# A change to a kernel

A Trainium2 kernel in raw Bass. Each change is traced through the code before it is run; then its result is given, and at the end why.

## The inputs

From the reference program:

~~~python
kernel_name = 'mk_xattn_ffn_d1_seqx_r2_6bf6b0'
~~~

The reference program's inputs, by name, type and shape:

~~~text
x: float32 [32, 512, 512]
ctx_1024: float32 [32, 512, 512]
L0_ffn_W_exp: float32 [512, 2048]
L0_ffn_b_exp: float32 [2048]
L0_ffn_up_weights: float32 [11, 1024, 2, 2]
L0_ffn_up_bias: float32 [2048]
L0_ffn_down_weights: float32 [11, 1024, 2, 2]
L0_ffn_W_con: float32 [2048, 512]
L0_ffn_b_con: float32 [512]
L0_ffn_down_bias: float32 [512]
~~~

## The kernel

This version passes the check below. Parts that the changes do not touch are left out, as marked.

~~~python
import concourse.bass as bass
from concourse import mybir
from contextlib import ExitStack
def xattn_ffn_program(nc, x_in, ctx_in, w_exp, b_exp, up_w, up_bias, down_w, w_con, b_con, down_bias, out):
    f32 = mybir.dt.float32
    f32r = mybir.dt.float32r
    i32 = mybir.dt.int32
    ALU = mybir.AluOpType
    ACT = mybir.ActivationFunctionType
    P = 128
    B, S, D = x_in.shape
    H = w_exp.shape[1]
    KD = D // P
    KH = H // P
    LOW = 7
    HIGH = up_w.shape[0] - LOW
    PAIRS = KH // 2
    E = P // KH
    R = P // E
    G = 4
    Q = 32
    J = 4
    T = B * S // (J * P)
    STEPS_PER_BATCH = S // (Q * J)
    DECAY = 0.9
    EPS = 1e-5
    U = T // 2
# ... lines 28 to 31 left out
    NX = 16
# ... lines 33 to 46 left out
    def token_rows(a):
        return a.rearrange("b s d -> (b s) d").rearrange("(g t j i) d -> g t i j d", g=G, t=T, j=J, i=Q)
    x_rows, ctx_rows, out_rows = token_rows(x_in), token_rows(ctx_in), token_rows(out)
    w1_dram = nc.dram_tensor("w1_products", (PER, P, 4 * P), f32, kind="Internal").ap()
    up_dram = nc.dram_tensor("up_low_folded", (KH, P, D), f32, kind="Internal").ap()
    w2_dram = nc.dram_tensor("w2_split", (NP, P, 2, 2, D), f32, kind="Internal").ap()
    es = ExitStack()
    with es:
        def sb(name, shape, dt=f32, stack=es):
            return stack.enter_context(nc.sbuf_tensor(name, shape, dt))
        def sem(name):
            return es.enter_context(nc.semaphore(name))
        fold = ExitStack()
        wexp = sb("wexp", [P, KD, H], stack=fold)
        WT = sb("WT", [P, KH, D], stack=fold)
        wcon = sb("wcon", [P, KH, D], stack=fold)
        Z = sb("Z", [P, KH, D], stack=fold)
        HX = sb("HX", [P, 2, R, P], stack=fold)
        LX = sb("LX", [P, 2, KH, P], stack=fold)
        half = sb("half", [P, KH * P // 2], stack=fold)
        sel = sb("sel", [P, HIGH + 2, 2, P], stack=fold)
        fold.close()
        over = ExitStack()
        W1f = sb("W1f", [P, KH, KD, P], stack=over)
        sb("gap_wt", [P, 32 * P], stack=over)
        csrc_a = sb("csrc_a", [P, 32 * P], f32r, stack=over)
        csrc_b = sb("csrc_b", [P, 32 * P], f32r, stack=over)
        sb("gap_wcon", [P, 80 * P], stack=over)
        parts_up = sb("parts_up", [P, 8 * P], f32r, stack=over)
        sb("gap_hx", [P, 60 * P], stack=over)
        sel_parts = sb("sel_parts", [P, 2, 2, P], f32r, stack=over)
        top_sel = sb("top_sel", [P, 4, 2, P], f32r, stack=over)
        stmp = sb("stmp", [P, 2, 4, 2 * P], stack=over)
        over.close()
        sums = ExitStack()
# ... lines 82 to 90 stand in the diff
        ghi = sb("ghi", [P, 2, 4, J * P], f32r)
        glo = sb("glo", [P, 2, 4, J * P], f32r)
        raw = sb("raw", [P, 2, KD, J * P])
        w1r = sb("w1r", [P, RING, 2, 2 * P], f32r)
        w2r = sb("w2r", [P, 2, 2, 2, D], f32r)
        g32 = sb("g32", [P, 4, J * P])
        st = sb("st", [P, 3, J * P])
        sb("gap_steady", [P, D])
        xop = sb("xop", [P, NM, 2, 2, J * P], f32r)
        xs1 = sb("x1", [P, 2 * J, D])
        neg_ident = sb("neg_ident", [P, P], f32r)
        sb("gap_sel", [P, D - P])
        xs = [sb("x0", [P, 2 * J, D]), xs1]
        kv = sb("kv", [P, J, D])
        kvT = sb("kvT", [P, D // Q, Q])
        decay = sb("decay", [P, D])
        bias_row = sb("bias_row", [P, D])
        ident = sb("ident", [P, P])
        scr = sb("scr", [P, 8 * P])
        carry = sb("carry", [P, D // Q])
        keep = sb("keep", [P, T + 1], i32)
# ... lines 112 to 124 left out
        same_e = scr[:, 128:128 + E]
# ... lines 126 to 131 left out
        bias_tmp = kvT[:, :, :].rearrange("p b i -> p (b i)")
        gelu_even = scr[:, 576:576 + KH]
        rank_matrix = scr[:, 768:768 + P]
        def rank_major(a):
            return a.rearrange("p (e r) -> p r e", e=E)
        def flat(a):
            return a.rearrange("p a b -> p (a b)")
        low_src = [flat(Z[:, 0:8, :]), flat(wcon[:, 8:16, :])]
        low_parts = [csrc_a[:, :], csrc_b[:, :]]
        low_rows = [a.rearrange("k (s n) -> k s n", s=2)
                    for a in (Z[0:KH, 8, 0:4 * P], flat(LX[:, 1, 0:4, :])[0:KH])]
        low_lanes = [flat(a)[0:KH, 0:6 * P].rearrange("k (n m) -> k n m", m=P)
                     for a in (Z[:, 14:16, :], wcon[:, 0:2, :])]
        top_src = [flat(Z[:, 10:12, :]), flat(WT[:, 8:10, :])]
        top_parts = [parts_up[:, :], csrc_a[:, 8 * P:16 * P]]
        top_choice = flat(HX[:, 0, 0:8, :]).rearrange("p (o b m) -> p o b m", o=4, b=2)
        part_choice = flat(HX[:, 0, 8:12, :]).rearrange("p (s b m) -> p s b m", s=2, b=2)
# ... lines 149 to 157 left out
        bias_loaded = sem("bias_loaded")
        wexp_loaded = [sem(f"wexp_loaded{c}") for c in range(4)]
# ... lines 160 to 165 left out
        ident_ready = sem("ident_ready")
        sel_zero = sem("sel_zero")
        sel_ready = sem("sel_ready")
        const_ready = sem("const_ready")
        const_base = sem("const_base")
        neg_ready = sem("neg_ready")
        mask_ready = sem("mask_ready")
        sel_rounded = sem("sel_rounded")
        parts_zeroed = [sem("parts_up_zeroed"), sem("parts_dn_zeroed")]
# ... lines 175 to 178 left out
        low_matrix_ready = sem("low_matrix_ready")
# ... lines 180 to 189 left out
        fold_made = sem("fold_made")
# ... lines 191 to 199 left out
        top_zeroed = sem("top_zeroed")
        top_sel_ready = sem("top_sel_ready")
        sel_padded = sem("sel_padded")
        lanes_ready = sem("lanes_ready")
        up_stored = sem("up_stored")
# ... lines 205 to 215 left out
        carry_saved = sem("carry_saved")
# ... lines 217 to 243 left out
        def moved_by(u):
            return u * (MOVES * NX)
        def turned_by(t, j):
            return (t - 2) * J + j
        def wait(eng, semaphore, value):
            if isinstance(value, int) and value <= 0:
                return
            eng.wait_ge(semaphore, value)
        block = es.enter_context(nc.Block())
        def supers(eng, body):
# ... lines 254 to 261 stand in the diff
        FOLD += [("tokens", i, "act") for i in range(2)]
        FOLD += [("high_dn", r, "act") for r in range(R - 3, R)]
        FOLD += [("tokens", i, "act") for i in range(2, J)]
        FOLD += [("turn_low", q, "act") for q in range(KH // 4)]
        FOLD += [("back", k, "act") for k in range(10)]
        FOLD += [("tokens", i, "act") for i in range(J, J + 2)]
        FOLD += [("back", k, "act") for k in range(10, KH)]
        FOLD += [("tokens", i, "act") for i in range(J + 2, 2 * J)]
        FOLD += [("low_dn", k, "split" if k % 2 else "act") for k in range(KH)]
        kept_count, kept_so_far = [], {"act": 0, "dve": 0}
        for _, _, who in FOLD:
# ... lines 273 to 275 left out
        def wait_kept(eng, kind, i):
            who, count = kept_count[fold_at(kind, i)]
            eng.wait_ge(fold_kept[who], count)
        def fold_at(kind, i):
            return [(a, b) for a, b, _ in FOLD].index((kind, i))
# ... lines 281 to 285 left out
        LOWS = LOW - 1
        WHOLE = range(2)
        PARTED = range(LOWS - 2, LOWS)
        PARTS = len(PARTED) + 1
        PLAIN = range(len(WHOLE), PARTED[0])
        def low_part(dn, stage, lane):
            rows, off, n = src_place(stage)
            return low_parts[dn][lane:lane + rows, off:off + n].rearrange("q (b x) -> q b x", b=2)
# ... lines 294 to 296 left out
        def parts_zero(dn):
            first, last = src_place(PARTED[0])[1], sum(src_place(PARTED[-1])[1:])
            return low_parts[dn][:, first:last].bitcast(f32)
        def spreads(dn, stage):
            return dn * (LOWS + HIGH) + stage + 1
        SPREAD_ORDER = (list(range(LOWS + HIGH)), [*range(PARTED[0]), *range(LOWS, LOWS + HIGH), *PARTED])
        def spread_count(dn, stage):
            return dn * (LOWS + HIGH) + SPREAD_ORDER[dn].index(stage) + 1
        UP_DONE = LOWS + HIGH
        ALL_DONE = 2 * UP_DONE
        def path_stage(eng, cur, prev, coef, stage):
            lanes, outer = coef.shape[0], coef.shape[1]
            return eng.tensor_tensor(out=cur.rearrange("p (o a l) -> p o a l", o=outer, a=2),
                                     in0=prev.rearrange("p (o l) -> p o l", o=outer).unsqueeze(2)
                                     .to_broadcast([lanes, outer, 2, 1 << stage]), in1=coef, op=ALU.mult)
        def top_part(dn, lane):
            return top_parts[dn][lane:lane + 4].rearrange("q (b x) -> q b x", b=2)
        def top_whole(dn):
            return top_src[dn][0:4].rearrange("q (x b) -> q b x", b=2)
        TOP_PLACE = ((4, 0, 1, 2), (0, 1, 2, 3))
        TOPS = len(TOP_PLACE[0])
        TOP_FREED = (None, PARTED[0] - 1, PARTED[0], LOWS - 1)
        def w1_columns(w, r):
            return w[:, :, :, r * E:(r + 1) * E].rearrange("p k c e -> p c k e")
        Zd = Z[:, :, :].rearrange("p a b -> p (a b)").rearrange("p (c h) -> p c h", c=KD)
        def kept(kind, i, bank):
            whole = bank[:, :]
# ... lines 324 to 330 stand in the diff
                return HX[:, 1, 4 * i:4 * i + 4, :].rearrange("p a b -> p (a b)"), whole
            if kind == "high_dn":
                return Zd[:, :, :].rearrange("p c (k r e) -> p c k r e", k=KH, r=R)[:, :, :, i, :],\
                    whole.rearrange("p (c k e) -> p c k e", c=KD, e=E)
            if kind == "turn_low":
                return LX[:, 1, 4 * i:4 * i + 4, :].rearrange("p a b -> p (a b)"), whole
            if kind == "tokens":
                return raw[:, i // J, :, :].rearrange("p c (g j i) -> p c g j i", g=G, j=J)[:, :, :, i % J, :],\
                    whole.rearrange("p (c g i) -> p c g i", c=KD, g=G)
            assert kind == "back"
            return wcon[:, i, :], whole
# ... lines 342 to 351 left out
        def w2_space_free(eng, i):
            slot, use = W2_USE[i]
            if use:
                eng.wait_ge(w2_stored[slot], use * NX)
            elif slot in W2_W1F:
                eng.wait_ge(w1_lo, NG * (W2_W1F[slot] % NP + 1))
            elif slot == W2_APART:
                eng.wait_ge(w1_lo, NG)
            elif slot == 5:
                eng.wait_ge(w1_lo, NG * (NP - 1))
            elif slot == 12:
                eng.wait_ge(w1_lo, NG * NP)
        def wait_w2_stored(eng, k):
            slot, use = W2_USE[W2_ORDER.index(k)]
            eng.wait_ge(w2_stored[slot], (use + 1) * NX)
# ... lines 367 to 378 left out
                return W1f[:, p, :, :].rearrange("p (m c) n -> p m (c n)", m=2)
            if g == 1:
                return W1f[:, p + NP, 2:4, :].rearrange("p (m c) n -> p m (c n)", m=1)
            return stmp[:, n % 2, :, :]
        def ctx_rows_of(h):
            return raw[:, 1, :, :] if h else kv[:, :, :]
        def x_source(m):
            h, c = ((0, 0), (0, 2), (0, 0), (0, 0), (1, 0), (1, 2), (0, 2))[m]
            return raw[:, h, c:c + 2, :]
        def by_token(a):
# ... lines 389 to 398 stand in the diff
                  .then_inc(low_loaded[dn], NX)
        LOW_LOADS = 1 + LOWS - len(WHOLE)
        def load_top(eng, weights, dn):
            eng.dma_start(top_src[dn][0:4], weights[LOW - 1].rearrange("(o n) a b -> o (n a b)", o=4))\
               .then_inc(top_loaded[dn], NX)
        def load_high(eng, weights, dn):
            for b in range(HIGH):
                rows, off, n = src_place(b)
                top = KH >> (b + 1)
                src = weights[LOW + b].rearrange("(i l e n) x y -> i e l (n x y)", i=top, e=E, n=R)
                dst = high_src[dn][0:rows, off:off + n].rearrange("q (l n) -> q l n", l=1 << b)
                for i in range(top):
                    eng.dma_start(dst[i * E:(i + 1) * E], src[i]).then_inc(high_loaded[dn], NX)
        def store_last_row(eng, j, groups):
            end = U - 1
            eng.wait_ge(yb_out, end * (NP * J) + ((NP - 1) * J + j + 1))
            eng.dma_start(out_rows[groups, end * 2 + 1, :, j, :],
                          xs[end % 2][Q * groups.start:Q * groups.stop, J + j, :]).then_inc(out_stored, NX)
        turned_out = kv[:, :, :].rearrange("p j d -> p (j d)").rearrange("p (c q n) -> p c q n", q=G, n=P)
        def move_xT(eng, h, q, moved):
            for g in range(G):
                eng.dma_start(raw[Q * q:Q * q + Q, h, :, g * P:(g + 1) * P],
                              turned_out[Q * g:Q * g + Q, :, q, :]).then_inc(moved, NX)
        @block.sync
        def _(sp):
            def load_tokens(dst, h, rows, t, loaded):
                for j in range(J):
                    sp.dma_start(dst[:, J * h + j, :], rows[:, t, :, j, :]).then_inc(loaded, NX)
            wexp_src = w_exp.rearrange("(c p) h -> p c h", p=P)
# ... lines 428 to 433 stand in the diff
            load_high(sp, up_w, 0)
            load_tokens(xs[0], 0, x_rows, 0, x_loaded[0])
            load_tokens(xs[0], 1, x_rows, 1, x_loaded[1])
# ... lines 437 to 443 stand in the diff
            for q in range(4):
                cols = slice(q * R * D // 4, (q + 1) * R * D // 4)
                sp.dma_start(flat(Z[:, :, :])[:, cols], up_src[:, cols]).then_inc(z_loaded[q], NX)
            load_tokens(raw[:, 1, :, :], 0, ctx_rows, 1, ctx_loaded[1])
            wcon_src = w_con.rearrange("(k e r) d -> (k e) (r d)", e=E, r=R)
            sp.wait_ge(coef_spread, spread_count(1, LOWS - 1))
            for part in range(2):
                cols = slice(part * R * D // 2, (part + 1) * R * D // 2)
                sp.dma_start(flat(wcon[:, :, :])[:, cols], wcon_src[:, cols]).then_inc(wcon_loaded[part], NX)
            def load_w1(n, slot):
# ... lines 454 to 551 left out
                        sp.wait_ge(d_done, u * (NP * 2 * J) + p * (2 * J))
                        load_w2((p + 1) % NP, first)
            supers(sp, body)
            end = U - 1
            for j in range(J):
                store_last_row(sp, j, slice(0, G // 2))
            sp.wait_ge(out_stored, end * (2 * J * NX) + 2 * J * NX)
            sp.wait_ge(last_stored, J * NX)
        @block.gpsimd
        def _(pool):
            nc.gpsimd.memset(ident[:, :], 0.0).then_inc(ident_zero, 1)
# ... lines 563 to 569 stand in the diff
                    v = a[0:rows, bit, :].rearrange("q (a b) -> q a b", b=1 << stage)
                    nc.gpsimd.affine_select(out=v, in_=v, compare_op=ALU.not_equal, fill=1.0, base=bit,
                                            pattern=[[-1, P >> stage], [0, 1 << stage]], channel_multiplier=2)\
                        .then_inc(sel_ready, 1)
            def choose_high(b):
                top = KH >> (b + 1)
                for bit in range(2):
                    v = sel[0:E * top, b, bit, :].rearrange("q (i t l e) -> q i t l e", t=2, l=1 << b, e=E)[:, :, bit]
                    nc.gpsimd.affine_select(out=v, in_=v, compare_op=ALU.not_equal, fill=1.0, base=0,
                                            pattern=[[-E, top], [0, 1 << b], [-1, E]], channel_multiplier=1)\
# ... lines 580 to 586 stand in the diff
            for bit in range(2):
# ... lines 588 to 597 stand in the diff
            nc.gpsimd.memset(neg_half[:, :], -0.5).then_inc(neg_ready, 1)
            nc.gpsimd.memset(eps[:, :], EPS).then_inc(neg_ready, 1)
            pool.wait_ge(bias_loaded, 4 * NX)
            nc.gpsimd.tensor_tensor(out=bias_row[:, :], in0=bias_row[:, :], in1=bias_tmp, op=ALU.add)\
                .then_inc(bias_row_ready, 1)
            pool.wait_ge(fold_made, fold_at("low_up", KH - 1) + 1)
            nc.gpsimd.memset(top_parts[1].bitcast(f32), 0.0).then_inc(top_zeroed, 1)
            def high_matrix(dn):
                pool.wait_ge(path_product, ALL_DONE if dn else UP_DONE)
                pool.wait_ge(mask_ready, 1)
                if dn:
                    pool.wait_ge(coef_spread, ALL_DONE)
                nc.gpsimd.tensor_tensor(
                    out=HX[:, dn, :, :].rearrange("p r (k e) -> p r k e", e=E),
                    in0=high_full.rearrange("p (r k) -> p r k", r=R).unsqueeze(3).to_broadcast([P, R, KH, E]),
                    in1=same_e.unsqueeze(1).unsqueeze(1).to_broadcast([P, R, KH, E]), op=ALU.mult)\
# ... lines 614 to 628 left out
            def add_bias(t, h, x, js=range(J)):
                for j in js:
                    pool.wait_ge(xn_ready, t * J + (j + 1))
                    nc.gpsimd.tensor_tensor(out=x[:, J * h + j, :], in0=x[:, J * h + j, :], in1=bias_row[:, :],
# ... lines 633 to 653 left out
            pool.wait_ge(low_matrix_ready, 2)
# ... lines 655 to 691 left out
            def body(u, x):
                for h in range(2):
                    rstd_rows(u * 2 + h)
                    rstd_gated(u * 2 + h)
                    add_bias(u * 2 + h, h, x)
            for u in range(1, U):
                body(u, xs[u % 2])
            end = U - 1
            pool.wait_ge(ya_out, U * J)
            for j in range(J):
# ... lines 702 to 708 stand in the diff
            def fold_step(kind, i):
                n = fold_at(kind, i)
                bank = ps_f[n % 3]
                if kind == "low_dn":
                    act.wait_ge(fold_made, n + 1)
                    w2_space_free(act, i)
                    act.activation(w2_slot(i)[:, 0, :], bank[:, :], ACT.Copy).then_inc(hi_split, 1)
                    if i % 2:
                        act.wait_ge(hi_taken, i // 2 + 1)
                        act.activation(w2_slot(i - 1)[:, 1, :], ps_f[(n - 1) % 3][:, :], ACT.Copy)\
                           .then_inc(fold_kept["act"], 1)
                elif FOLD[n][2] == "act":
                    act.wait_ge(fold_made, n + 1)
                    act.activation(*kept(kind, i, bank), ACT.Copy).then_inc(fold_kept["act"], 1)
            def square(u, h):
                act.wait_ge(ctx_loaded[h], (u + 1) * (J * NX))
                act.activation(ctx_rows_of(h), ctx_rows_of(h), ACT.Square).then_inc(squared, 1)
            def coefs_hi(dn, stage):
                act.wait_ge(low_loaded[dn], LOW_LOADS * NX)
                act.wait_ge(parts_zeroed[dn], 1)
                act.activation(low_part(dn, stage, 0), low_whole(dn, stage), ACT.Copy).then_inc(coef_hi, 1)
            def weights_hi(n, groups=range(NG)):
# ... lines 731 to 735 left out
                for g in groups:
# ... lines 737 to 740 left out
                    act.activation(w1_stage(n, g)[:, :, 0, :], w1_group(n, g), ACT.Copy).then_inc(w1_hi, 1)
            def tokens_hi(u, m, first):
# ... lines 743 to 750 left out
                    if first:
                        wait_kept(act, "tokens", 2 * J - 1)
                    else:
                        act.wait_ge(xT_moved[1], moved_by(u))
                else:
                    act.wait_ge(xsum_ready, u * 4 + {3: 1, 4: 2, 2: 3, 6: 4}[m])
                act.activation(xop[:, XPOS[m], 0, :, :], x_source(m), ACT.Copy).then_inc(xhi_ready, 1)
            def top_hi(dn):
                act.wait_ge(top_loaded[dn], NX)
                act.wait_ge(top_zeroed, dn + 1)
# ... lines 761 to 780 stand in the diff
            act.wait_ge(path_product, UP_DONE)
            act.wait_ge(mask_ready, 1)
            for e in range(E):
                last = act.activation(HX[:, 0, :, :].rearrange("p r (k e) -> p r k e", e=E)[:, :, :, e],
                                      high_full.rearrange("p (r k) -> p r k", r=R), ACT.Copy, scale=same_e[:, e:e + 1])
            last.then_inc(high_matrix_ready, 1)
            for r in range(R):
                fold_step("high_up", r)
                if r == 6:
                    square(0, 1)
                    act.wait_ge(coef_spread, ALL_DONE)
                    act.activation(neg_ident[:, :], ident[:, :], ACT.Copy, scale=-1.0).then_inc(neg_ident_ready, 1)
                if r == 13:
                    act.wait_ge(bcol_turned, 1)
                    act.activation(bcol, ps[4][:, 256:256 + 2 * KH], ACT.Copy).then_inc(bcol_kept, 1)
# ... lines 796 to 800 left out
            act.activation(yb, ps[4][:, 256:256 + KH], ACT.Copy).then_inc(yb_kept, 1)
            act.wait_ge(high_matrix_ready, 2)
            act.activation(rank_matrix.rearrange("p (r e) -> p r e", e=E), rank_major(ident[:, :]), ACT.Copy)\
# ... lines 804 to 850 left out
            def body(u, par, first, last):
                def copy(p, i, bank, m):
                    act.wait_ge(m_done, u * PER + (p * NM + m + 1))
                    act.activation(st[:, i, :], bank[:, :], ACT.Copy).then_inc(copied, 1)
# ... lines 855 to 864 left out
                def round_g(p, q, n):
# ... lines 866 to 868 left out
                    act.activation(ghi[:, p % 2, q, :], g32[:, q, :], ACT.Copy).then_inc(ghi_ready, 1)
                for p in range(NP):
# ... lines 871 to 875 left out
                    if first and p == 2:
                        square(u + 1, 1)
# ... lines 878 to 885 left out
                    if first and p == 0:
# ... lines 887 to 895 left out
                        act.activation(gelu_bias[:, :], ps_yb[:, 0:KH], ACT.Copy).then_inc(gelu_bias_ready, 1)
# ... lines 897 to 906 left out
                    if first and p == 1:
                        square(u + 1, 0)
# ... lines 909 to 914 left out
                    if p == 0 and not first and not last:
                        square(u + 1, 0)
                    if p == 1 and not first and not last:
                        square(u + 1, 1)
# ... lines 919 to 925 left out
                    else:
                        gelu_direct(p, 3, p + NP)
                        gelu_summed(p, 2, p)
                        round_g(p, 2, 4)
                        round_g(p, 3, 4)
                    if ahead:
                        tokens_hi(u + 1, 5, False)
            supers(act, body)
            for j in range(J):
                store_last_row(act, j, slice(G // 2, G))
# ... lines 936 to 953 stand in the diff
                    order = "p (l a o) -> p o a l"
                if not first and stage >= PARTED[0]:
                    order = "p (o l a) -> p o a l"
                return a.rearrange(order, o=outer, a=2, l=1 << stage)
            def path_products(dn, first, stages, places, full, spare, outer):
                prev = None
                for stage in range(stages):
                    n = outer << (stage + 1)
                    cur = (full if (stages - 1 - stage) % 2 == 0 else spare)[:, 0:n]
                    bank, col = places[stage]
                    dve.wait_ge(coef_spread, spread_count(dn, first + max(stage, PARTED[0] - 1)))
# ... lines 965 to 977 left out
            def lane_rows(dn):
                dve.wait_ge(low_loaded[dn], LOW_LOADS * NX)
                for stage in WHOLE:
# ... lines 981 to 985 left out
            def coefs_lo(dn, stages=PARTED):
                for stage in stages:
                    i = stage - PARTED[0]
                    dve.wait_ge(coef_hi, dn * PARTS + i + 1)
                    nc.vector.tensor_tensor(out=low_part(dn, stage, Q), in0=low_whole(dn, stage),
                                            in1=low_part(dn, stage, 0).bitcast(f32), op=ALU.subtract)\
                        .then_inc(coef_lo, 1)
            def top_lo(dn):
                dve.wait_ge(coef_hi, dn * PARTS + PARTS)
                nc.vector.tensor_tensor(out=top_part(dn, Q), in0=top_whole(dn), in1=top_part(dn, 0).bitcast(f32),
                                        op=ALU.subtract).then_inc(coef_lo, 1)
            def low_products(dn):
                if dn:
                    dve.wait_ge(low_matrix_ready, 1)
                path_products(dn, 0, LOWS, LOW_PLACE, half[:, :], flat(LX[:, dn, :, :]), KH)
            def top_products(dn):
                dve.wait_ge(path_product, spreads(dn, LOWS - 1))
                for c, bank in enumerate(TOP_PLACE[dn]):
                    dve.wait_ge(top_spread, dn * TOPS + c + 1)
                    whole, paths = LX[:, dn, 4 * c:4 * c + 4, :], half[:, 2 * c * P:2 * (c + 1) * P]
                    coef = spread_view(ps[bank][:, :], 0, LOW - 1, KH // 4)
                    if dn:
                        last = nc.vector.tensor_tensor(
                            out=whole.rearrange("p o (r a e) -> p o a e r", r=R, a=2),
                            in0=paths.rearrange("p (o e r) -> p o e r", o=KH // 4, r=R).unsqueeze(2)
                            .to_broadcast([P, KH // 4, 2, E // 2, R]),
                            in1=coef.rearrange("p o a (e r) -> p o a e r", r=R), op=ALU.mult)
                    else:
                        last = path_stage(nc.vector, flat(whole), paths, coef, LOW - 1)
                last.then_inc(low_matrix_ready, 1)
            def high_products(dn):
                if dn:
                    dve.wait_ge(high_matrix_ready, 1)
                path_products(dn, LOWS, HIGH, HIGH_PLACE, high_full, high_half, R)
            def fold_step(kind, i):
                n = fold_at(kind, i)
                bank = ps_f[n % 3]
                if kind == "low_dn":
                    if i % 2 == 0:
                        return
                    dve.wait_ge(hi_split, i + 1)
                    nc.vector.tensor_tensor(out=w2_slot(i)[:, 1, :], in0=bank[:, :], in1=w2_slot(i)[:, 0, :].bitcast(f32),
                                            op=ALU.subtract).then_inc(fold_kept["dve"], 1)
                elif FOLD[n][2] == "dve":
                    dve.wait_ge(fold_made, n + 1)
                    nc.vector.tensor_copy(*kept(kind, i, bank)).then_inc(fold_kept["dve"], 1)
# ... lines 1032 to 1036 left out
            turned = kv[:, :, :].rearrange("p j d -> p (j d)").rearrange("p (b j i) -> p b j i", j=J, i=Q)
            def scan_chunk(t, h, j):
# ... lines 1039 to 1048 left out
                dve.wait_ge(carry_saved, n + 1)
                nc.vector.scalar_tensor_tensor(out=kvT[:, :, 0], in0=carry[:, :], scalar=DECAY, in1=kvT[:, :, 0],
# ... lines 1051 to 1053 left out
                nc.vector.tensor_tensor_scan(out=flat, data0=decay[:, :], data1=flat, initial=0.0,
                                             op0=ALU.mult, op1=ALU.add).then_inc(scanned, 1)
                dve.wait_ge(scanned, n + 1)
                if j < J - 1:
                    nc.vector.tensor_copy(carry[:, :], kvT[:, :, Q - 1]).then_inc(carry_saved, 1)
                else:
                    nc.vector.tensor_scalar(carry[:, :].bitcast(i32), kvT[:, :, Q - 1].bitcast(i32),
                                            keep[:, bass.ds(t, 1)], None, ALU.bitwise_and).then_inc(carry_saved, 1)
# ... lines 1062 to 1123 left out
            def token_sum(u, i, first=False):
                r11, r12 = raw[:, 0, 0:2, :], raw[:, 1, 0:2, :]
                r21, r22 = raw[:, 0, 2:4, :], raw[:, 1, 2:4, :]
                if i == 0:
                    if first:
                        wait_kept(dve, "tokens", 2 * J - 1)
                    else:
                        dve.wait_ge(xT_moved[1], moved_by(u))
                    dve.wait_ge(xlo_ready, u * NM + 1)
                if i in (1, 2, 3):
                    dve.wait_ge(xsum_ready, u * 4 + i)
                if i == 2:
# ... lines 1136 to 1152 stand in the diff
            lane_rows(1)
            coefs_lo(1)
            dve.wait_ge(const_ready, 2)
            dve.wait_ge(bias_row_ready, 1)
            for j in range(J):
                scan_chunk(0, 0, j)
            stats1(0, 0, xs[0], range(J))
            high_products(0)
            dve.wait_ge(mean1_ready, J)
            stats1(0, 1, xs[0], range(J), means=False)
# ... lines 1163 to 1370 left out
        def _(pe):
            pe.wait_ge(ident_ready, 1)
            def spread(dn):
# ... lines 1374 to 1381 left out
                def whole_spread(place, stage):
                    bank, col = place
                    n = 2 << stage
                    for i in range(n):
                        at = col + i * KH
                        last = nc.tensor.matmul(ps[bank][:, at:at + KH], low_lanes[dn][:, n - 2 + i, :], ident[0:KH, 0:KH],
                                                start=True, stop=True)
                    last.then_inc(coef_spread, 1)
                def parted_spread(place, stage):
                    rows, off, n = src_place(stage)
                    bank = place[0]
                    for c in range(n // 1024):
                        for bit in range(2):
                            at = off + bit * (n // 2) + c * 512
                            last = nc.tensor.matmul(ps[bank + c][:, :], sel_parts[:, stage - PARTED[0], bit, :],
# ... lines 1397 to 1399 left out
                def top(cs):
                    pe.wait_ge(top_sel_ready, 4)
                    pe.wait_ge(coef_lo, dn * PARTS + PARTS)
                    for c in cs:
                        if dn:
                            pe.wait_ge(path_product, spreads(dn, LOWS - 1))
                        elif TOP_FREED[c] is not None:
                            pe.wait_ge(path_product, spreads(dn, TOP_FREED[c]))
                        for bit in range(2):
                            last = nc.tensor.matmul(ps[TOP_PLACE[dn][c]][:, :], top_sel[:, c, bit, :],
                                                    top_parts[dn][:, bit * 512:(bit + 1) * 512],
                                                    start=(bit == 0), stop=(bit == 1))
                        last.then_inc(top_spread, 1)
                def low(stages):
                    pe.wait_ge(low_loaded[dn], LOW_LOADS * NX)
                    for stage in stages:
                        if dn:
                            pe.wait_ge(path_product, max(stage, 3) + 1)
                        if stage in WHOLE:
                            pe.wait_ge(lanes_ready, 3 * dn + 2 * stage + 1)
                            whole_spread(LOW_PLACE[stage], stage)
                        elif stage in PARTED:
                            i = stage - PARTED[0]
                            pe.wait_ge(sel_rounded, 2)
                            pe.wait_ge(coef_lo, dn * PARTS + i + 1)
                            parted_spread(LOW_PLACE[stage], stage)
                        else:
                            pe.wait_ge(sel_ready, 2 * (LOWS - stage))
                            stage_spread(low_src[dn], LOW_PLACE[stage], stage, HIGH + stage - PLAIN[0], "q (o l a b) -> q o a l b")
                def high(stages):
                    pe.wait_ge(high_loaded[dn], HIGH_LOADS * NX)
                    pe.wait_ge(sel_ready, 2 * (len(PARTED) + len(PLAIN) + HIGH))
                    if dn:
                        pe.wait_ge(path_product, UP_DONE)
                    for b in stages:
                        stage_spread(high_src[dn], HIGH_PLACE[b], b, b, "q (l o a b) -> q o a l b")
                return low, high, top
            def fold_step(kind, i):
                n = fold_at(kind, i)
                bank = ps_f[n % 3]
                if n >= 3:
                    who, count = kept_count[n - 3]
                    pe.wait_ge(fold_kept[who], count)
                if kind == "low_up":
                    nc.tensor.matmul(bank[:, :], LX[:, 0, i, :], WT[:, i, :], start=True, stop=True)\
                        .then_inc(fold_made, 1)
                    return
                if kind == "low_dn":
                    k = W2_ORDER[i]
                    wait_kept(pe, "back", k)
                    nc.tensor.matmul(bank[:, :], LX[:, 1, k, :], wcon[:, k, :], start=True, stop=True)\
                        .then_inc(fold_made, 1)
                    if i % 2:
                        pe.wait_ge(neg_ident_ready, 1)
                        pe.wait_ge(hi_split, i)
                        nc.tensor.matmul(ps_f[(n - 1) % 3][:, :], neg_ident[:, :], w2_slot(i - 1)[:, 0, :],
                                         start=False, stop=True, skip_group_check=True).then_inc(hi_taken, 1)
                    return
                if kind == "tokens":
                    pe.wait_ge(xn_ready, i + 1)
                for c in range(4):
                    o = bank[:, c * P:(c + 1) * P]
                    block_c = slice(c * P, (c + 1) * P)
                    if kind == "WT":
                        last = nc.tensor.transpose(o, wexp[:, c, i * P:(i + 1) * P], ident[:, :])
                    elif kind == "high_up":
                        last = nc.tensor.matmul(o, Z[:, i, block_c], HX[:, 0, i, :], start=True, stop=True)
                    elif kind == "turn_high":
                        last = nc.tensor.transpose(o, HX[:, 1, 4 * i + c, :], ident[:, :])
                    elif kind == "high_dn":
                        last = nc.tensor.matmul(o, wcon[:, i, block_c], HX[:, 1, i, :], start=True, stop=True)
                    elif kind == "turn_low":
                        last = nc.tensor.matmul(o, LX[:, 1, 4 * i + c, :], rank_major(ident[:, :]), start=True, stop=True)
                    elif kind == "tokens":
                        last = nc.tensor.transpose(o, kv[:, i % J, block_c], ident[:, :])
                    elif kind == "back":
                        last = nc.tensor.transpose(o, Zd[:, c, i * P:(i + 1) * P], ident[:, :])
# ... lines 1477 to 1495 stand in the diff
            spread_low_dn(range(PARTED[0]))
            spread_high_dn(range(HIGH))
            pe.wait_ge(high_matrix_ready, 1)
            for r in range(R):
                if r % 4 == 0:
                    pe.wait_ge(z_loaded[r // 4], NX)
                fold_step("high_up", r)
                if r == 3:
                    spread_low_dn(PARTED)
                if r == 9:
                    spread_top_dn((0, 1, 2, 3))
                if r == 11:
                    pe.wait_ge(path_product, ALL_DONE)
                    pe.wait_ge(bias_loaded, 4 * NX)
                    nc.tensor.transpose(ps[4][:, 256:256 + 2 * KH], bias_rows, ident[0:2 * KH, 0:2 * KH])\
# ... lines 1511 to 1528 left out
            pe.wait_ge(low_matrix_ready, 2)
# ... lines 1530 to 1683 left out
~~~

## The check

Each version is built for the chip and then run in the instruction-level simulator with its race detector on. The run must end, and the outputs must be finite and agree with the reference within bounds. A version can fail by a data race, a semaphore race, a deadlock, NaN or inf, wrong values, a read of memory that it has not written, or a refusal by the build. The simulator fills memory that was never written with NaN and refuses most reads of bytes that still belong to an earlier tile. The race detector takes semaphore waits and drains, with what follows from them, as order. Queue order serves between TensorE's matmuls and transposes, except in the row-tile case below; on another engine it does not order a compute instruction's write after an earlier compute instruction's read, whatever the distance. It also counts as data races, when nothing orders them, two engines on one PSUM bank and 32-partition quadrant, reads included; two matmuls from different row tiles of one tiling mode into one bank and quadrant; and two Pool instructions in which different Q7 cores both read or both write the same 16 partitions, the cores being counted from each operand's start partition. A wait on an engine's compute instruction covers its earlier compute instructions. Most reads of SBUF or PSUM bytes last written under another tensor's name are refused, padding included.

## Change 1, to the kernel above

~~~diff
--- before.py
+++ after.py
@@ -82,9 +82,6 @@
         sb("gap_next_x", [P, 304 * P], stack=sums)
         w2x = sb("w2x", [P, 4, 2, D], f32r, stack=sums)
         sums.close()
-        folded = ExitStack()
-        low_folded = sb("low_folded", [P, KH, D], stack=folded)
-        folded.close()
         early = ExitStack()
         w2s = sb("w2s", [P, KH, D], f32r, stack=early)
         early.close()
@@ -254,8 +251,10 @@
             body(0, 0, first=True, last=False)
             for u in range(1, U):
                 body(u, u % 2, first=False, last=(u == U - 1))
-        FOLD = [("WT", k, "dve" if k in (1, 3) else "act") for k in range(KH)]
-        FOLD += [("low_up", k, "act") for k in range(KH)]
+        FOLD = [("WT", k, "act") for k in range(12)]
+        FOLD += [("low_up", k, "act") for k in range(KH // 2)]
+        FOLD += [("WT", k, "act") for k in range(12, KH)]
+        FOLD += [("low_up", k, "act") for k in range(KH // 2, KH)]
         FOLD += [("high_up", r, "act") for r in range(R)]
         FOLD += [("turn_high", q, "act") for q in range(R // 4)]
         FOLD += [("high_dn", r, "act") for r in range(R - 3)]
@@ -324,7 +323,7 @@
             if kind == "WT":
                 return WT[:, i, :], whole
             if kind == "low_up":
-                return low_folded[:, i, :], whole
+                return Z[:, i, :], whole
             if kind == "high_up":
                 return w1_columns(W1f, i), whole.rearrange("p (c k e) -> p c k e", c=KD, e=E)
             if kind == "turn_high":
@@ -389,10 +388,11 @@
             return a.rearrange("p (g j i) -> p g j i", g=G, i=Q)
         def by_chunk(a):
             return a.rearrange("p (j g i) -> p g j i", g=G, i=Q)
-        def load_coefs(eng, weights, dn):
+        def load_lanes(eng, weights, dn):
             eng.dma_start(low_rows[dn], weights[0:len(WHOLE)].rearrange("s (k n) a b -> k s (n a b)", k=KH))\
                .then_inc(low_loaded[dn], NX)
-            for stage in range(len(WHOLE), LOWS):
+        def load_stages(eng, weights, dn, stages):
+            for stage in stages:
                 rows, off, n = src_place(stage)
                 src = weights[stage].rearrange("(k q l) a b -> q k (l a b)", k=KH, q=rows)
                 eng.dma_start(low_src[dn][0:rows, off:off + n].rearrange("q (k n) -> q k n", k=KH), src)\
@@ -428,6 +428,7 @@
             def load_wexp(q):
                 part = slice(q * H // 4, (q + 1) * H // 4)
                 sp.dma_start(wexp[:, :, part], wexp_src[:, :, part]).then_inc(wexp_loaded[q], NX)
+            load_stages(sp, up_w, 0, reversed(PARTED))
             for q in range(4):
                 load_wexp(q)
             load_tokens(kv, 0, ctx_rows, 0, ctx_loaded[0])
@@ -437,7 +438,7 @@
             for k in range(KH):
                 who, count = kept_count[fold_at("low_up", k)]
                 sp.wait_ge(fold_kept[who], count)
-                sp.dma_start(up_dram[k], low_folded[:, k, :]).then_inc(up_stored, NX)
+                sp.dma_start(up_dram[k], Z[:, k, :]).then_inc(up_stored, NX)
             load_top(sp, down_w, 1)
             up_src = up_dram.rearrange("k (e r) d -> (k e) (r d)", e=E)
             sp.wait_ge(up_stored, KH * NX)
@@ -563,7 +564,7 @@
             pool.wait_ge(ident_zero, 1)
             nc.gpsimd.affine_select(out=ident[:, :], in_=ident[:, :], compare_op=ALU.not_equal, fill=1.0, base=0,
                                     pattern=[[-1, P]], channel_multiplier=1).then_inc(ident_ready, 1)
-            pool.wait_ge(sel_zero, 1)
+            nc.gpsimd.memset(parts_zero(1), 0.0).then_inc(parts_zeroed[1], 1)
             def choose(a, stage):
                 rows = (P // 2) >> stage
                 for bit in range(2):
@@ -580,7 +581,7 @@
                         .then_inc(sel_ready, 1)
             nc.gpsimd.memset(sel_parts[:, :, :, :].bitcast(f32), 0.0).then_inc(sel_padded, 1)
             nc.gpsimd.memset(top_sel[:, :, :, :].bitcast(f32), 0.0).then_inc(sel_padded, 1)
-            pool.wait_ge(sel_zero, 2)
+            pool.wait_ge(sel_zero, 1)
             for stage in reversed(PARTED):
                 choose(part_choice[:, stage - PARTED[0]], stage)
             v = top_choice[0:Q].rearrange("q o b (h m) -> q o b h m", h=2)
@@ -588,10 +589,11 @@
                 nc.gpsimd.affine_select(out=v[:, :, bit, bit, :], in_=v[:, :, bit, bit, :], compare_op=ALU.not_equal,
                                         fill=1.0, base=0, pattern=[[-1, 4], [0, P // 2]], channel_multiplier=1)\
                     .then_inc(top_sel_ready, 1)
+            pool.wait_ge(sel_zero, 2)
             for stage in reversed(PLAIN):
                 choose(sel[:, HIGH + stage - PLAIN[0]], stage)
-            load_coefs(pool, down_w, 1)
-            nc.gpsimd.memset(parts_zero(1), 0.0).then_inc(parts_zeroed[1], 1)
+            load_lanes(pool, down_w, 1)
+            load_stages(pool, down_w, 1, range(len(WHOLE), LOWS))
             load_high(pool, down_w, 1)
             for b in range(HIGH):
                 choose_high(b)
@@ -702,7 +704,8 @@
                 pool.dma_start(out_rows[:, end * 2, :, j, :], xs[end % 2][:, j, :]).then_inc(last_stored, NX)
         @block.scalar
         def _(act):
-            load_coefs(act, up_w, 0)
+            load_lanes(act, up_w, 0)
+            load_stages(act, up_w, 0, PLAIN)
             load_top(act, up_w, 0)
             act.dma_start(bias_rows[0:KH, :], b_exp.rearrange("(k p) -> k p", p=P)).then_inc(bias_loaded, NX)
             act.dma_start(bias_rows[KH:2 * KH, :], up_bias.rearrange("(k p) -> k p", p=P)).then_inc(bias_loaded, NX)
@@ -761,20 +764,33 @@
                 act.activation(top_part(dn, 0), top_whole(dn), ACT.Copy).then_inc(coef_hi, 1)
             act.wait_ge(ident_ready, 1)
             act.activation(scr[:, 1016:1024], ident[:, 0:8], ACT.Gelu)
-            for k in range(KH):
-                if k == KH // 2:
-                    for stage in PARTED:
-                        coefs_hi(0, stage)
-                    top_hi(0)
-                    act.dma_start(bias_row[:, :], b_con.partition_broadcast(P)).then_inc(bias_loaded, NX)
-                    act.dma_start(bias_tmp, down_bias.partition_broadcast(P)).then_inc(bias_loaded, NX)
-                    for stage in PARTED:
-                        coefs_hi(1, stage)
+            for stage in PARTED:
+                coefs_hi(0, stage)
+            act.wait_ge(sel_padded, 2)
+            act.wait_ge(sel_ready, 2 * len(PARTED))
+            for lane in (0, Q):
+                act.activation(sel_parts[lane:lane + Q], part_choice[0:Q], ACT.Copy).then_inc(sel_rounded, 1)
+            act.dma_start(bias_row[:, :], b_con.partition_broadcast(P)).then_inc(bias_loaded, NX)
+            act.dma_start(bias_tmp, down_bias.partition_broadcast(P)).then_inc(bias_loaded, NX)
+            fold_step("WT", 0)
+            top_hi(0)
+            fold_step("WT", 1)
+            act.wait_ge(top_sel_ready, 2)
+            for lane in (0, Q):
+                act.activation(top_sel[lane:lane + Q], top_choice[0:Q], ACT.Copy).then_inc(top_sel_ready, 1)
+            for k in range(2, 10):
                 fold_step("WT", k)
-            for k in range(KH):
+            for stage in PARTED:
+                coefs_hi(1, stage)
+            for k in range(10, 12):
+                fold_step("WT", k)
+            for k in range(KH // 2):
                 fold_step("low_up", k)
-                if k == 1:
-                    square(0, 0)
+            for k in range(12, KH):
+                fold_step("WT", k)
+            square(0, 0)
+            for k in range(KH // 2, KH):
+                fold_step("low_up", k)
             top_hi(1)
             act.dma_start(hc_up, up_w[LOW:LOW + HIGH].rearrange("s (m p) a b -> p s m (a b)", p=P))\
                .then_inc(coef_loaded, NX)
@@ -936,18 +952,8 @@
         @block.vector
         def _(dve):
             nc.vector.memset(HX[0:Q, 0, 0:12, :], 0.0).then_inc(sel_zero, 1)
+            nc.vector.memset(parts_zero(0), 0.0).then_inc(parts_zeroed[0], 1)
             nc.vector.memset(sel[:, :, :, :], 0.0).then_inc(sel_zero, 1)
-            nc.vector.memset(decay[:, :], DECAY).then_inc(const_base, 1)
-            nc.vector.memset(keep[:, :], -1).then_inc(const_base, 1)
-            nc.vector.memset(carry[:, :], 0.0).then_inc(carry_saved, 1)
-            nc.vector.memset(parts_zero(0), 0.0).then_inc(parts_zeroed[0], 1)
-            nc.vector.memset(top_parts[0].bitcast(f32), 0.0).then_inc(top_zeroed, 1)
-            dve.wait_ge(const_base, 2)
-            nc.vector.memset(decay[:, :].rearrange("p (b i) -> p b i", i=Q)[:, :, 0:1], 0.0).then_inc(const_ready, 1)
-            nc.vector.memset(keep[:, STEPS_PER_BATCH - 1:T:STEPS_PER_BATCH], 0).then_inc(const_ready, 1)
-            dve.wait_ge(ident_ready, 1)
-            nc.vector.reduce_sum(same_e, ident[:, :].rearrange("p (k e) -> p e k", e=E), axis=mybir.AxisListType.X)\
-                .then_inc(mask_ready, 1)
             def spread_view(a, first, stage, outer):
                 order = "p (o a l) -> p o a l"
                 if not first and stage in WHOLE:
@@ -1136,17 +1142,18 @@
                     dve.wait_ge(xlo_ready, u * NM + (XPOS[3] + 1))
                 out, a, b = ((r11, r12, r11), (r12, r22, r12), (r11, r22, r11), (r21, r21, r11))[i]
                 nc.vector.tensor_tensor(out=out, in0=a, in1=b, op=ALU.subtract).then_inc(xsum_ready, 1)
-            for k in range(KH // 4):
-                fold_step("WT", k)
-            dve.wait_ge(sel_padded, 2)
-            dve.wait_ge(sel_ready, 2 * len(PARTED))
-            nc.vector.tensor_copy(sel_parts[0:Q], part_choice[0:Q]).then_inc(sel_rounded, 1)
             lane_rows(0)
-            nc.vector.tensor_copy(sel_parts[Q:2 * Q], part_choice[0:Q]).then_inc(sel_rounded, 1)
+            nc.vector.memset(top_parts[0].bitcast(f32), 0.0).then_inc(top_zeroed, 1)
             coefs_lo(0)
-            dve.wait_ge(top_sel_ready, 2)
-            for lane in (0, Q):
-                nc.vector.tensor_copy(top_sel[lane:lane + Q], top_choice[0:Q]).then_inc(top_sel_ready, 1)
+            nc.vector.memset(decay[:, :], DECAY).then_inc(const_base, 1)
+            nc.vector.memset(keep[:, :], -1).then_inc(const_base, 1)
+            nc.vector.memset(carry[:, :], 0.0).then_inc(carry_saved, 1)
+            dve.wait_ge(const_base, 2)
+            nc.vector.memset(decay[:, :].rearrange("p (b i) -> p b i", i=Q)[:, :, 0:1], 0.0).then_inc(const_ready, 1)
+            nc.vector.memset(keep[:, STEPS_PER_BATCH - 1:T:STEPS_PER_BATCH], 0).then_inc(const_ready, 1)
+            dve.wait_ge(ident_ready, 1)
+            nc.vector.reduce_sum(same_e, ident[:, :].rearrange("p (k e) -> p e k", e=E), axis=mybir.AxisListType.X)\
+                .then_inc(mask_ready, 1)
             top_lo(0)
             low_products(0)
             top_products(0)
@@ -1477,19 +1484,27 @@
                 last.then_inc(fold_made, 1)
             spread_low, spread_high, spread_top = spread(0)
             spread_low_dn, spread_high_dn, spread_top_dn = spread(1)
+            spread_low(WHOLE)
+            for k in range(12):
+                if k % 4 == 0:
+                    pe.wait_ge(wexp_loaded[k // 4], NX)
+                if k == 2:
+                    spread_low(PLAIN)
+                if k == 4:
+                    spread_low(PARTED)
+                if k == 6:
+                    spread_top((0, 1))
+                if k == 8:
+                    spread_top((2,))
+                if k == 10:
+                    spread_top((3,))
+                fold_step("WT", k)
+            pe.wait_ge(low_matrix_ready, 1)
             for k in range(KH):
                 if k == KH // 2:
-                    spread_low(range(LOWS))
-                if k % 4 == 0:
-                    pe.wait_ge(wexp_loaded[k // 4], NX)
-                if k == 3 * KH // 4:
-                    spread_top((0, 1))
-                if k == 3 * KH // 4 + 2:
-                    spread_top((2,))
-                fold_step("WT", k)
-            spread_top((3,))
-            pe.wait_ge(low_matrix_ready, 1)
-            for k in range(KH):
+                    pe.wait_ge(wexp_loaded[3], NX)
+                    for i in range(12, KH):
+                        fold_step("WT", i)
                 wait_kept(pe, "WT", k)
                 fold_step("low_up", k)
             spread_high(range(HIGH))
~~~

### Trace

1. Hunks in order.
 - `low_folded` and its stack go.
 - `FOLD` becomes WT 0-11, low_up 0-7, WT 12-15, low_up 8-15, all "act".
 - `kept("low_up")` now writes `Z[:, i, :]`.
 - `load_coefs` splits into `load_lanes` and `load_stages`.
 - SP loads the PARTED stages of `up_w` first, and stores `up_dram[k]` from `Z`.
 - Pool: `parts_zero(1)` moves up, the `sel_zero` waits move, and the loads are split.
 - ACT: loads split, `coefs_hi(0, ...)` moves ahead of the folds and `top_hi(0)` to just after WT 0, ACT takes the `sel_parts` and `top_sel` copies, and `square(0, 0)` moves.
 - DVE: constants move later, and its WT folds and selector copies go.
 - PE: spreads are interleaved with WT 0-11, and WT 12-15 sit inside the low_up loop.

2. Sizes. `src_place` is left out, but `rows = (P // 2) >> stage` and the uses fit KH=16, D=512, E=8, R=16, HIGH=4. In units of P columns: `wexp` 0-64, `WT` 64-128, `wcon` 128-192, `Z` 192-256, `HX` 256-288, `LX` 288-320, `half` 320-328. In `over`: `W1f` 0-64, `csrc_a` 96-128 (WT rows 8-15), `csrc_b` 128-160 (wcon rows 0-7), `parts_up` 240-248 (Z rows 12-13), `sel_parts` 308-312 and `top_sel` 312-320 (in LX[:, 1]). Removing `low_folded`, which sat on `wexp`, moves no other tensor, since its stack was opened and closed at the same base.

3. FOLD order per engine. ACT runs WT 0, 1, 2-9, 10-11, low_up 0-7, WT 12-15, low_up 8-15. PE runs WT 0-11, then low_up 0-7, at `k == KH // 2` WT 12-15, then 8-15. Both equal FOLD. Bank `n % 3`: WT 12 has n=20, and PE waits for the kept count of n=17 (low_up 5), already issued by ACT. The last, low_up 15, is n=31, so Pool's `fold_at("low_up", KH - 1) + 1` is still 32. DVE has no WT entry left and makes no WT call. Counts agree.

4. Does Z still hold live inputs when low_up writes it? Residents: `low_src[0]` rows 0-7, `low_rows[0]` row 8, `top_src[0]` rows 10-11, `parts_up` rows 12-13, `low_lanes[0]` rows 14-15. PE starts low_up after `pe.wait_ge(low_matrix_ready, 1)`, incremented by the last `top_products(0)` stage on DVE. Before it DVE has run `lane_rows`, `coefs_lo`, `top_lo`, and waited for coef_hi 3, for coef_spread through the parted stages, and for `top_spread` 4. These cover every ACT and PE reader. ACT writes Z after `fold_made`, so even ACT's own earlier reads are ordered through DVE and PE.

5. `high_src[0]` is defined in left-out lines, and `spread_high` runs after low_up. Could it lie in Z? In the version that passes, SP's `dma_start(flat(Z...)[:, cols], up_src...)` waits only for `up_stored`, which nothing orders after the high spread; a source in Z would already race with it. So its place is outside Z, and the new writes do not meet it.

6. Stores from Z. SP waits `fold_kept` for each low_up k and issues the store; the reload waits `up_stored` at KH*NX, the full total, which means all the reads landed. ACT's writes to Z precede that. The Z bytes high_up reads are then last written under the name `Z`.

7. WT against `low_parts[0]`. Stage 4 starts at column 960, so the parted data covers 103.5-127.5: WT rows 9 to 15. PE issues `spread_low(PARTED)` at k == 4, before WT 4. ACT writes WT 9 only after `fold_made` 10, and the Trainium skill's TensorE page says matmuls complete in program order. DVE's read of lane 0 finished before `coef_lo`, which PE waited on. WT 12-15 come later still. Does Pool's memset of `top_parts[1]` (WT 10-11) or SP's `load_top` (WT 8-9) hit a live row? Both follow all sixteen low_up products.

8. `wexp` is read until WT 15. The first writer of that space is now `W1f`, by ACT after high_up products, hence after WT 15 on PE. Removing `low_folded` is what lets WT 12-15 run after low_up 0.

9. Loads. `low_loaded[0]` gets 1 lanes + 2 PLAIN + 2 PARTED = 5; `LOW_LOADS = 1 + 6 - 2` = 5. Every printed wait is for the full total, so two issuing queues cannot satisfy it early. `low_loaded[1]`: 1 + 4 = 5.

10. Pool. `part_choice` and `top_choice` lie in `HX[0:Q, 0, 0:12]`, zeroed by DVE's first memset, so `sel_zero` 1 suffices; `sel` needs the 2, waited before PLAIN. `sel_ready`: stages 5 and 4 give 4, stage 3 gives 6, stage 2 gives 8. PE's `2 * (LOWS - stage)` is 8 and 6. `parts_zero(1)` covers 135.5-159.5; `low_lanes[1]` ends at 134 and `low_src[1]` starts at 160: no overlap.

11. ACT selector copies. It waits `sel_padded` 2 and `sel_ready` 4, then writes partitions 0-31 and 32-63 of `sel_parts`, each [32, 2, 2, 128]; `sel_rounded` reaches 2, PE's value. For `top_sel`, Pool gives 2, ACT waits 2 and adds 2, PE waits 4. Copying from partition 0 to start 32 uses quadrant-aligned starts; both operands are SBUF, which ScalarE may read and write. ACT later overwrites `HX[:, 0]` after `path_product` UP_DONE, which stands behind PE's waits on both copies.

12. Deadlock? PE first needs lanes_ready 1, then 3, from DVE, which runs `lane_rows(0)` after three memsets and a load wait (its body is partly left out). ACT before WT 0 waits on loads, `parts_zeroed[0]`, and Pool's selectors, which need only `sel_zero` 1. `top_hi(0)` needs `top_zeroed` 1, placed after `lane_rows(0)`. PE at k=4 needs coef_lo 2: DVE `coefs_lo(0)`, after ACT's first two. At k=6 it needs coef_lo 3 and `path_product` 4: ACT's `top_hi` stands after WT 0 and the `top_sel` copies after WT 1, both passed. At k=8 and 10 it needs path_product 5 and 6, whose spreads were issued by k=4. ACT's `coefs_hi(1)` waits only on Pool's loads and memset. `square(0, 0)` waits for kv, loaded by SP before its fold waits. No cycle.

13. PSUM. WHOLE and PLAIN spreads are now split by WT 0-1. DVE's first path stage waits for `spread_count(dn, 3)` = 4, after PLAIN, so it does not read those stages between writes. Top chunks keep their `TOP_FREED` waits. The `ps_f` banks were already in use beside low spreads.

14. Semaphores and constants. `coef_hi` goes 1, 2, top 3, then 4, 5; DVE waits the same. `top_zeroed`: DVE first, Pool's after fold_made 32, later than ACT's wait for 1. `decay`, `keep`, `carry` are set before `scan_chunk`; the second writes wait for `const_base` 2. `same_e` follows `ident_ready`, and its readers wait for `mask_ready`. `bias_loaded` is waited at its total of 4*NX.

15. Weighing. The riskiest new access is ACT's low_up write into Z, over staging and `parts_up`; `pe.wait_ge(low_matrix_ready, 1)` closes it. Remaining doubt lies in left-out lines such as `lane_rows` and the place tables. The forecast is that the check passes.

Verdict before the run: it passes the check (chance of passing: 84 in 100).

### Result

The version passed the check. It also gave the right result on a Trainium2 chip.

## Why change 1 passed

A near version failed with a data race:

~~~text
RaceCondition: Single-core race (core 0)
WRITE(low_folded) without proper synchronization with prior op WRITE(wexp) that updates wexp_loaded3 to 16, but this WRITE only waited on wexp_loaded3 >= 0. The prior op is SDMA packets on HWDGE queue of SP (qSPDynamicHW) engines 0,1,2,3,4,5,6,7,8,9,10,11,12,13,14,15 (#5 on engine 0).
Prior Instruction I-57 :  SP DMACopy out=[dt.float32@wexp_set+1536:[[8192, 128], [2048, 4], [1, 512]]] in=[dt.float32@in_L0_ffn_W_exp_dram_set+1536:[[2048, 128], [262144, 4], [1, 512]]] queue=qSPDynamicHW mode=Copy oob_is_err=True cce_op=AluOpType.bypass single_packet=False ant_dge_precooked=True  update:S[wexp_loaded3]+=16
[cut]
~~~

From that version to this one:

~~~diff
--- before.py
+++ after.py
@@ -83,7 +83,4 @@
         w2x = sb("w2x", [P, 4, 2, D], f32r, stack=sums)
         sums.close()
-        folded = ExitStack()
-        low_folded = sb("low_folded", [P, KH, D], stack=folded)
-        folded.close()
         early = ExitStack()
         w2s = sb("w2s", [P, KH, D], f32r, stack=early)
@@ -327,5 +324,5 @@
                 return WT[:, i, :], whole
             if kind == "low_up":
-                return low_folded[:, i, :], whole
+                return Z[:, i, :], whole
             if kind == "high_up":
                 return w1_columns(W1f, i), whole.rearrange("p (c k e) -> p c k e", c=KD, e=E)
@@ -442,5 +439,5 @@
                 who, count = kept_count[fold_at("low_up", k)]
                 sp.wait_ge(fold_kept[who], count)
-                sp.dma_start(up_dram[k], low_folded[:, k, :]).then_inc(up_stored, NX)
+                sp.dma_start(up_dram[k], Z[:, k, :]).then_inc(up_stored, NX)
             load_top(sp, down_w, 1)
             up_src = up_dram.rearrange("k (e r) d -> (k e) (r d)", e=E)
~~~

The change makes PE run WT 12-15 after low_up 7, so `wexp` is still live during low_up 0-7. `low_folded` lay on the same bytes as `wexp`.

In the near version, ACT's low_up copies wrote there while PE reached `pe.wait_ge(wexp_loaded[3], NX)` only at `k == KH // 2`. Row k of `low_folded` is bytes 2048k to 2048k + 2047. The load into `wexp_set+1536` fills elements 1536-2047 of each 2048, so rows 3, 7, 11 and 15. Rows 3 and 7 are written before any wait on `wexp_loaded3`, as the message says ("only waited on wexp_loaded3 >= 0"). The message does not print the writer; it is likely low_up 3. Ordering that load alone would still leave rows 3 and 7 overwriting columns that WT 12-15 read (not run).

With `return Z[:, i, :], whole` the next writer of those bytes is `W1f`, after every WT product. The danger moves to Z, which holds low inputs, lanes, top inputs and `parts_up`. `pe.wait_ge(low_matrix_ready, 1)` before the first low_up closes it: `top_products(0)` signals only after all their readers. SP stores each row after its `fold_kept` wait and reloads Z at `KH * NX`.

The rule, writes over a DMA's destination must be ordered after the DMA, as by a wait on its semaphore, comes from the check and the message.

The trace in hindsight. The forecast was right. Step 8 decided it: it saw that removing `low_folded` "is what lets WT 12-15 run after low_up 0"; step 4 closed the new home in Z. Step 7's column 960 rests on `src_place`, and steps 5 and 12 touch the left-out place of `high_src[0]` and body of `lane_rows`; step 5 places `high_src[0]` by inference from the passing version. The simulator pass settles those doubts for the checker, and the separate chip run gave the right result.

To carry over. When part of a fold is moved later, check every buffer laid over its source: each write there that is to replace the source must follow both the source's load and the last late read of the same bytes. If the output moves instead, list what lives in the new place and find the wait behind its last reader.
